# A change to a kernel

A Trainium2 kernel in raw Bass. Each change is traced through the code before it is run; then its result is given, and at the end why.

## The inputs

From the reference program:

~~~python
kernel_name = 'mk_flamingo_gated_d2_seqx_r8_46d15c'
~~~

The reference program's inputs, by name, type and shape:

~~~text
x: float32 [2, 256, 128]
ctx_1024: float32 [2, 512, 128]
mask_1x1xSxS2_bk0: bool [1, 1, 256, 512]
mask_BxSxS2_bk1: bool [2, 256, 512]
g_xattn: float32 [2]
g_ffn: float32 [2]
L0_xattn_Wq: float32 [128, 128]
L0_xattn_bq: float32 [128]
L0_xattn_Wk: float32 [128, 128]
L0_xattn_bk: float32 [128]
L0_xattn_Wv: float32 [128, 128]
L0_xattn_bv: float32 [128]
L0_xattn_Wo: float32 [128, 128]
L0_xattn_bo: float32 [128]
L0_ffn_weight: float32 [128, 128]
L1_xattn_W_Q: float32 [1024, 128]
L1_xattn_b_Q: float32 [1024]
L1_xattn_W_K: float32 [1024, 128]
L1_xattn_b_K: float32 [1024]
L1_xattn_W_V: float32 [1024, 128]
L1_xattn_b_V: float32 [1024]
L1_xattn_W_out: float32 [128, 1024]
L1_xattn_b_out: float32 [128]
L1_ffn_Wg: float32 [128, 32]
L1_ffn_W1: float32 [32, 128, 64]
L1_ffn_W2: float32 [32, 64, 128]
L1_ffn_W3: float32 [32, 128, 64]
L1_ffn_Ws1: float32 [128, 128]
L1_ffn_Ws2: float32 [128, 128]
L1_ffn_Ws3: float32 [128, 128]
~~~

## The kernel

This version passes the check below. Parts that the changes do not touch are left out, as marked.

~~~python
import concourse.bass as bass
from concourse import mybir
from contextlib import ExitStack
F32 = mybir.dt.float32
F32R = mybir.dt.float32r
BF16 = mybir.dt.bfloat16
U8 = mybir.dt.uint8
ALU = mybir.AluOpType
ACT = mybir.ActivationFunctionType
X = mybir.AxisListType.X
P = 128
B, SQ, SK = 2, 256, 512
TOK = B * SQ
NT = TOK // P
NC = B * SK // P
NQ = SQ // P
# ... lines 17 to 23 left out
EXPERTS, HID, TOP = 32, 64, 4
CAP = 4 * TOK * TOP // EXPERTS
PAIRS = EXPERTS // 2
# ... lines 27 to 31 left out
NKQ = 3
class Block:
    def __init__(self, m, layer, b, g, first):
        self.m, self.layer, self.b, self.g, self.first = m, layer, b, g, first
# ... lines 36 to 38 left out
        self.end = first + self.units
# ... lines 40 to 43 left out
        self.out_at = self.copy_at + (0 if last else 1)
def make_blocks():
    blocks, first = [], 0
    for layer in range(2):
        for b in range(B):
            for g in range((4, 8)[layer]):
                blocks.append(Block(len(blocks), layer, b, g, first))
                first = blocks[-1].end
    return blocks
BLOCKS = make_blocks()
TOTAL = BLOCKS[-1].end
EXPERTS_AT = TOTAL - 1
QUADS = PAIRS // 2
STEPS = QUADS + 1
# ... lines 58 to 65 stand in the diff
TWO_BANKS_AT = 60
def make_plan():
    before = [("k", 0), ("kn", 0), ("ln", 0, 0), ("q", 0), ("qn", 0)]
    plan = {1: [("v0", 0)]}
    for k in BLOCKS[8:]:
        early = 1 if k.m == 10 else 0
        plan.setdefault(k.first - early - (14 if k.m == 9 else 13 if k.g or k.b else 15), []).append(("k", k.m))
        plan.setdefault(k.first - early - (12 if k.m < 10 else 11), []).append(("q", k.m))
    for n, name in enumerate(("kn", "qn", "v0")):
        plan.setdefault(LN01_AT + 7 + 2 * n, []).append((name, 1))
    for two in range(8):
        for half in range(2):
            plan.setdefault(BLOCKS[8 + 2 * two].first - 4 + 4 * half, []).append(("v1", two, half))
    plan.setdefault(21, []).append(("turn_fw",))
    plan.setdefault(LN01_AT + 5, []).append(("ln", 0, 1))
    for k in (BLOCKS[3], BLOCKS[7]):
        plan.setdefault(k.out_at, []).append(("out", k.b))
    for b in range(B):
        for o, job in ((1, ("turn_x", b)), (3, ("rotate", b)), (7, ("turn_xq", b)), (9, ("ffn", b)),
                       (14, ("ln", 2, b))):
            plan.setdefault(Y_DONE[0, b] + o, []).append(job)
    after = {}
    for o, name in ((4, "ln"), (6, "logits"), (12, "rank"), (14, "turn_gate")):
        for b in range(B):
            job = (name, 3, b) if name == "ln" else (name, b)
            if b:
                after.setdefault(LATE_JOBS[name], []).append(job)
# ... lines 93 to 99 left out
    for j in order:
        if j in before or j == ("logits", 1):
            i = {"k": 0, "kn": 1, "ln": 2, "logits": 2, "q": 3, "qn": 0}[j[0]]
# ... lines 103 to 111 left out
    after = {o: tuple(js) for o, js in after.items()}
    return before, plan, after, number, place, highs
BEFORE, PLAN, AFTER, NUMBER, PLACE, HIGHS = make_plan()
SECOND_BANK = next(j for j in PLACE if PLACE[j] == (1, 1))
# ... lines 116 to 142 left out
def unit(u):
    k = [k for k in BLOCKS if k.first <= u < k.end][0]
    return (k, *divmod(u - k.first, NQ))
def build(nc, a, out):
    ctx = ExitStack()
    with ctx:
        def sb(name, shape, dt=F32):
            return ctx.enter_context(nc.sbuf_tensor(name, shape, dt))
        def sem(name):
            return ctx.enter_context(nc.semaphore(name))
        bank = [ctx.enter_context(nc.psum_tensor(f"bank{i}", [P, 512], F32)) for i in range(8)]
        score_bank = [bank[0], bank[1], bank[6]]
        turn_bank = bank[2:4]
        mix_bank, y_bank = bank[4], bank[7]
        turn_bank0 = [bank[2], bank[3], bank[7]]
        job_banks = [bank[5], bank[6], bank[7], bank[3]]
        u_bank, v_bank, moe_bank = (bank[0], bank[2]), (bank[1], bank[3], bank[5]), (bank[4], bank[7])
# ... lines 160 to 169 left out
        x_sb = sb("x_sb", [P, NT, P])
        xn = sb("xn", [P, NT, P])
# ... lines 172 to 174 left out
        stats = sb("stats", [P, NT, 6])
        mv = sb("mv", [P, NT, 2])
        veps = sb("veps", [P, NT])
        rstd = sb("rstd", [P, NT])
# ... lines 179 to 221 left out
        fcol = sb("fcol", [P, 4])
        xq = sb("xq", [P, NQ, P])
        xqT = sb("xqT", [P, SQ])
        qs = sb("qs", [P, 3, NQ])
        gateT = [xqT[0:EXPERTS, :], xq[0:EXPERTS, :, :].rearrange("p t c -> p (t c)")]
        wg = sb("wg", [P, EXPERTS])
        we2 = sb("we2", [P, HALVES, P])
        m0_u8 = we2[:, 4:6, :].rearrange("p e c -> p (e c)").bitcast(U8).rearrange("p (t k) -> p t k", t=NQ)
        m1_u8 = we2[:, 0:4, :].rearrange("p e c -> p (e c)").bitcast(U8).rearrange("p (b t k) -> p b t k", b=B, t=NQ)
        lg = sb("lg", [P, NQ])
        ls = sb("ls", [P, NQ])
        lr = sb("lr", [P, NQ])
        top8 = sb("top8", [P, NQ, 8])
        room = sb("room", [P, NQ])
# ... lines 236 to 241 stand in the diff
        early = w1_early[:, :, :, :, :].rearrange("p g n i c -> p (g n i c)")
        def w1_part(n, g):
            return (w1_early if g < 4 else w1_late)[:, g % 4, n, :, :]
        def w1_values(n, g):
            return (w1_early if g < 4 else w1_late)[:, g % 4:g % 4 + 2, n, 2, :]
        flat = probsT[:, :, :, :, :].rearrange("p a h k q -> p (a h k q)")
        silu = flat[:, 2048:3072].rearrange("p (i t) -> p i t", i=2)
        hidT = masked
        gate_rows = [flat[:, c + 2 * SQ * i:c + 2 * SQ * (i + 1)] for c in (3072, 7168) for i in range(2)]
        q1_flat = q1[:, :, :, :, :].rearrange("p s h n q -> p (s h n q)")
        hid_high, hid_low = (q1_flat[:, 6 * SQ * i:6 * SQ * (i + 1)].rearrange("p (i t) -> p i t", i=RING) for i in range(2))
        yT = tmp[:, :, :].rearrange("p t c -> p (t c)")
        low_flat = k1_low[:, :, :].rearrange("p i k -> p (i k)")
        query_flat = q1_split[:, :, :, :].rearrange("p i n q -> p (i n q)")
# ... lines 256 to 268 left out
        late_ready = sem("late_ready")
# ... lines 270 to 273 left out
        dve_step = sem("dve_step")
# ... lines 275 to 290 left out
        job_done = sem("job_done")
        job_free = [sem("job_free0"), sem("job_free1"), sem("logits_free"), sem("first_q_free")]
        half_done = sem("half_done")
        high_ready = sem("high_ready")
        split_step = sem("split_step")
        ctx_split = sem("ctx_split")
        k_staged = [sem("k_staged0"), sem("k_staged1")]
        q_staged = [sem("q_staged0"), sem("q_staged1")]
        stacked0 = [sem(f"stacked0_{i}") for i in range(4)]
        val_ready = sem("val_ready")
        w1_split = sem("w1_split")
        x1_high_ready = sem("x1_high_ready")
        k_stacked = [sem(f"k_stacked{i}") for i in range(NKQ)]
        q_stacked = [sem(f"q_stacked{i}") for i in range(NKQ)]
        q0_ready = sem("q0_ready")
        y_used = sem("y_used")
        bias_scaled = sem("bias_scaled")
# ... lines 308 to 313 stand in the diff
        gate_loaded = [sem(f"gate_loaded{i}") for i in range(GATE_SLOTS)]
        u_ready = sem("u_ready")
        v_ready = sem("v_ready")
        silu_ready = sem("silu_ready")
        prod_ready = sem("prod_ready")
        hid_ready = sem("hid_ready")
        high_hid_ready = sem("high_hid_ready")
        low_hid_ready = sem("low_hid_ready")
        last_low_ready = sem("last_low_ready")
        weights_split = sem("weights_split")
        yT_ready = sem("yT_ready")
        y_turned = sem("y_turned")
        down_done = sem("down_done")
        stored = sem("stored")
# ... lines 328 to 335 left out
        def jobs_done(groups):
            return 1 + max(n for j, n in NUMBER.items() if (j[0] in ("k", "q") and j[1] - 16 in groups)
                           or (j[0] == "v1" and 2 * j[1] - 8 in groups))
        def freed(job):
            return job_free[PLACE[job][0]], PLACE[job][1] + 1
# ... lines 341 to 345 left out
        def _(sp):
# ... lines 347 to 352 left out
            sp.dma_start(x_sb[:, NQ:NT, :], a["x"][:, NQ:NT, :]).then_inc(ld["x1"], 16)
# ... lines 354 to 356 left out
            def stage_k0(b):
                sp.wait_ge(*freed(("kn", b)))
                for low, src in ((0, k1_high[:, b, :]), (1, k1_low[:, b, :])):
                    sp.dma_start(staged_k[b, :, low::2, :].bitcast(F32),
                                 src.bitcast(F32).unsqueeze(1).to_broadcast([P, 2, SK])).then_inc(k_staged[b], 16)
            def stage_q0(b):
                sp.wait_ge(*freed(("qn", b)))
                for low in range(2):
                    sp.dma_start(staged_q[b, :, 2 * low:2 * low + 2, :].bitcast(F32),
                                 q1_split[:, b, low, :].bitcast(F32).unsqueeze(1).to_broadcast([P, 2, SQ])).then_inc(q_staged[b], 16)
# ... lines 367 to 384 left out
            sp.wait_ge(late_ready, 3)
# ... lines 386 to 399 left out
            def stack_k(k):
                i, s = k.m % 2, k.m % NKQ
                sp.wait_ge(*freed(("k", k.m)))
# ... lines 403 to 406 left out
            def stack_q(k):
                i, s = k.m % 2, k.m % NKQ
                sp.wait_ge(*freed(("q", k.m)))
                sp.wait_ge(scored, BLOCKS[k.m - NKQ].end)
                for h in range(2):
                    sp.dma_start(q1[own[h], s, h, :, :].bitcast(F32),
                                 q1_split[own[h], i, 0, :].bitcast(F32).unsqueeze(1).to_broadcast([64, 2, SQ])).then_inc(q_stacked[s], 16)
                    sp.dma_start(q1_both[own[1 - h], s, h, :].bitcast(F32),
                                 q1_split[own[h], i, 1, :].bitcast(F32)).then_inc(q_stacked[s], 16)
            for t in sorted(PLAN):
                for j in PLAN[t]:
                    if j[0] in ("k", "q") and BLOCKS[j[1]].layer == 1:
                        (stack_k if j[0] == "k" else stack_q)(BLOCKS[j[1]])
                        n = j[1] - PIECES_FROM
                        if j[0] == "q" and 0 <= n < 9:
                            w, name, part = (we1, we3, we2)[n % 3], ("we1", "we3", "we2")[n % 3], EXPERT_PIECES[n // 3]
                            sp.wait_ge(job_done, NUMBER["out", B - 1] + 1)
# ... lines 424 to 439 left out
            sp.wait_ge(job_done, jobs_done(range(8)))
            for b in range(B):
                sp.wait_ge(*freed(("turn_gate", b)))
# ... lines 443 to 450 left out
        def _(pool):
            late = [0]
            def publish_late(ins):
                late[0] += 1
                ins.then_inc(late_ready, 1)
                pool.wait_ge(late_ready, late[0])
            def rstd_of(n, b):
# ... lines 458 to 461 left out
                if (n, b) in BY_POOL:
                    pool.wait_ge(rstd_ready, LN[n, b] + 1)
                    for i in ts:
                        pool.tensor_scalar(xn[:, i, :], x_sb[:, i, :], mv[:, i, 0:1], rstd[:, i:i + 1],
                                           ALU.subtract, ALU.mult).then_inc(xn_by_pool, 1)
            def norm(u):
                pool.wait_ge(recipped, u + 1)
                p = probs[:, u % NP, :]
                pool.tensor_scalar(p, p, rsum[:, u % NCOL:u % NCOL + 1], 1.0, ALU.mult, ALU.mult).then_inc(normed, 1)
            splits = [0]
            def split(high, low, full, ready):
                splits[0] += 1
                pool.tensor_scalar(high, full, 1.0, 1.0, ALU.mult, ALU.mult).then_inc(split_step, 1)
# ... lines 475 to 487 left out
            def split_weights(n):
# ... lines 489 to 492 left out
                elif n < 12:
                    pool.wait_ge(job_done, jobs_done(range(4)))
# ... lines 495 to 497 left out
                else:
                    pool.wait_ge(job_done, jobs_done(range(8)))
# ... lines 500 to 518 left out
            pool.tensor_scalar(mask0[:, :, :], m0_u8[:, :, :], FAR, -FAR, ALU.mult, ALU.add).then_inc(mask_ready[0], 1)
            pool.wait_ge(fw_ready, 1)
            publish_late(pool.memset(val[:, 1:NV, :, :], 0.0))
            def values(b, g):
                if b:
                    pool.wait_ge(mixed, g + 1)
                pool.wait_ge(*freed(("v0", b)))
                cols_of = [x[:, :, :].rearrange("p k (h j c) -> p k h j c", h=4, j=4)[:, :, :, g, :] for x in (val[:, g, :, :], v_flat)]
                pool.tensor_scalar(cols_of[0], cols_of[1], 1.0, 1.0, ALU.mult, ALU.mult).then_inc(val_ready, 1)
            def scale_bias(layer):
# ... lines 529 to 531 left out
                pool.tensor_scalar(bo[:, :], bo[:, :], tanh_g[:, layer:layer + 1], 1.0, ALU.mult, ALU.mult).then_inc(bias_scaled, 1)
            def add_bias(layer, b):
# ... lines 534 to 536 left out
                pool.tensor_tensor(x, x, (bo0, bo1)[layer][:, :].unsqueeze(1).to_broadcast([P, NQ, P]), ALU.add).then_inc(biased, 1)
            for t in range(-LEAD, TOTAL):
# ... lines 539 to 566 left out
                if t >= 12 and t % 2 == 0 and t < 12 + 2 * B * NQ:
                    pool.wait_ge(ld["m1"], 16)
                    b, i = divmod((t - 12) // 2, NQ)
                    pool.tensor_scalar(mask1[:, b, i, :], m1_u8[:, b, i, :], -FAR, 0.0, ALU.mult,
                                       ALU.add).then_inc(mask_ready[1], 1)
                if t == TOTAL // 2 + 8:
                    pool.wait_ge(normed, t + LEAD - 2)
                    publish_late(pool.memset(ones32[:, :], 1.0))
                    publish_late(pool.memset(ones_b[:, :], 1.0))
                    publish_late(pool.affine_select(out=before_b[:, :], in_=ones_b[:, :], compare_op=ALU.is_gt,
# ... lines 577 to 584 left out
        def _(act):
# ... lines 586 to 588 left out
            def exp(u):
# ... lines 590 to 595 left out
                act.activation(probs[:, u % NP, :], masked[:, u % NS, :], ACT.Exp, scale=-1.0,
                               bias=neg_max[:, c:c + 1], accum_out=sums[:, c:c + 1]).then_inc(exped, 1)
# ... lines 598 to 606 left out
            def mix_copy(k):
                n = mixes(k)
                act.wait_ge(mixed, k.m + 1)
                if n in (3, 4):
                    act.wait_ge(job_done, NUMBER["out", n - 3] + 1)
                elif n > 4:
                    act.wait_ge(projected_out, n - 4)
                bias = bv1[:, k.g:k.g + 1] if k.layer else bv0[:, 0:1]
                act.activation(mixT[:, n % 2, :], mix_bank[:, 0:SQ], ACT.Identity, bias=bias).then_inc(mix_copied, 1)
            def job(j):
                name, n = j[0], NUMBER[j]
                if name in ("v0", "v1", "ffn", "rank", "rotate", "out"):
                    return
                job_bank, free = job_banks[PLACE[j][0]], job_free[PLACE[j][0]]
                act.wait_ge(job_done, n + 1)
                if name in ("k", "q"):
# ... lines 623 to 625 left out
                    if k.layer == 0:
                        high, sign, bias = ((high_q, lo_q, minus_bq0), (high_k, lo_k, minus_bk0))[name == "k"]
                        act.wait_ge(minus_ready, 2)
                        act.activation(high, job_bank[:, 0:cols], ACT.Identity, bias=bias[:, 0:1],
                                       scale=sign[:, 0:1]).then_inc(high_ready, 1)
                        return
                    bias = (bq1, bk1)[name == "k"]
# ... lines 633 to 641 left out
                    act.activation(high, job_bank[:, 0:cols], ACT.Identity, bias=bias[:, row]).then_inc(high_ready, 1)
                elif name == "kn":
                    act.activation(k1_high[:, j[1], :], job_bank[:, :], ACT.Identity, bias=bk0[:, 0:1]).then_inc(high_ready, 1)
                elif name == "qn":
                    act.activation(q1_split[:, j[1], 0, :], job_bank[:, 0:SQ], ACT.Identity, bias=bq0[:, 0:1]).then_inc(high_ready, 1)
                elif name == "ln":
                    ts = ln_tiles(*j[1:])
                    c = slice(ts[0] * P, (ts[-1] + 1) * P)
                    if j[1] == 2:
                        act.activation(x1_high[:, c], job_bank[:, 0:SQ], ACT.Copy).then_inc(x1_high_ready, 1)
                    elif j[1] == 3:
                        act.activation(xnT[:, 0, c], job_bank[:, 0:SQ], ACT.Copy).then_inc(half_done, 1)
                        act.activation(x1_high[:, c], job_bank[:, 0:SQ], ACT.Copy).then_inc(x1_high_ready, 1)
                    else:
                        act.activation(xnT[:, j[1] % 3, c], job_bank[:, 0:SQ], ACT.Copy).then_inc(free, 1)
                elif name == "turn_x":
                    act.activation(xnT[:, 1, j[1] * SQ:(j[1] + 1) * SQ], job_bank[:, 0:SQ], ACT.Copy).then_inc(free, 1)
                elif name == "turn_fw":
                    act.activation(fwT[:, :], job_bank[:, 0:P], ACT.Copy).then_inc(free, 1)
# ... lines 661 to 667 stand in the diff
                        ins.then_inc(*((free, 1) if t == NQ - 1 else (half_done, 1)))
                elif name == "turn_gate":
                    act.activation(gateT[j[1]], job_bank[0:EXPERTS, 0:SQ], ACT.Copy).then_inc(free, 1)
            act.wait_ge(warm_ready, 1)
            act.activation(warm[:, :], warm[:, :], ACT.Exp)
            act.wait_ge(ld["cols"], 16)
            for j in BEFORE:
                job(j)
            act.activation(tanh_g[:, :], gates[:, :], ACT.Tanh).then_inc(tanh_ready, 1)
            def attend(t):
                for k in BLOCKS:
                    if t == k.copy_at and (k.layer or k.g == 3):
                        mix_copy(k)
                for j in PLAN.get(t - 1, ()):
# ... lines 682 to 686 left out
            for t in range(-LEAD, EXPERTS_AT):
                attend(t)
                if t == EXPERTS_AT - 1:
                    act.activation(warm[:, :], warm[:, :], ACT.Silu)
# ... lines 691 to 701 left out
            for b in range(B):
                for p in range(HALVES):
                    e, n = b * STEPS + p // 2, b * HALVES + p
                    if b == 0 and p % 2 == 0:
                        attend(EXPERTS_AT + p)
                        attend(EXPERTS_AT + p + 1)
                    for j in AFTER.get(n - 1, ()):
                        if j not in (("ln", 3, 1), ("logits", 1)):
                            job(j)
                    if p % 2 == 0:
                        wide = 2 * SQ if p < PAIRS else SQ
                        act.wait_ge(u_ready, e + 1)
                        if e >= 2:
                            act.wait_ge(hid_ready, e - 1)
# ... lines 716 to 722 stand in the diff
                    if n == HALVES + 7:
                        copy_y(0)
            high_hid(2 * STEPS - 1)
            copy_y(1)
        @block.vector
        def _(dve):
            steps = [0]
            def step(ins):
                steps[0] += 1
                ins.then_inc(dve_step, 1)
                dve.wait_ge(dve_step, steps[0])
            def steps_of(instructions):
                for ins in instructions:
                    steps[0] += 1
                    ins.then_inc(dve_step, 1)
                dve.wait_ge(dve_step, steps[0])
            def ln_stats(n, b):
                ts = ln_tiles(n, b)
                steps_of([dve.bn_stats(stats[:, t, :], x_sb[:, t, :]) for t in ts])
                steps_of([dve.bn_aggr(mv[:, t, :], stats[:, t, :]) for t in ts])
                cols = slice(ts[0], ts[-1] + 1)
                dve.tensor_scalar(veps[:, cols], mv[:, cols, 1], LN_EPS, None, ALU.add).then_inc(var_ready, 1)
            def ln_norm(n, b):
                dve.wait_ge(rstd_ready, LN[n, b] + 1)
                for t in ln_tiles(n, b):
                    dve.tensor_scalar(xn[:, t, :], x_sb[:, t, :], mv[:, t, 0:1], rstd[:, t:t + 1],
                                      ALU.subtract, ALU.mult).then_inc(xn_ready, 1)
            def add_y(layer, b, gate):
                x = x_sb[:, NQ * b:NQ * b + NQ, :]
                y = (job_banks[PLACE["out", b][0]][:, 0:SQ] if layer == 0 else moe_bank[0][:, 0:SQ] if layer == 2
                     else y_bank[:, b * SQ:b * SQ + SQ]).rearrange("p (t c) -> p t c", c=P)
                used, n = freed(("out", b)) if layer == 0 else (y_used, 2 * layer + b - 1)
                if layer < 2:
                    dve.wait_ge(biased, (1, 2, 3, 4)[2 * layer + b])
                dve.scalar_tensor_tensor(out=x, in0=y, scalar=tanh_g[:, gate:gate + 1], in1=x,
                                         op0=ALU.mult, op1=ALU.add).then_inc(used, 1)
                dve.wait_ge(used, n)
            def mask_max(u):
# ... lines 761 to 766 left out
                dve.tensor_tensor_reduce(out=masked[:, u % NS, :], in0=score_bank[score_home(u)][:, :], in1=mask,
                                         scale=-float(k.depth) ** -0.5, scalar=3.0e38, op0=ALU.add, op1=ALU.min,
                                         accum_out=neg_max[:, c:c + 1]).then_inc(maxed, 1)
            def recip(u):
# ... lines 771 to 774 left out
                dve.reciprocal(rsum[:, c:c + 1], sums[:, c:c + 1]).then_inc(recipped, 1)
# ... lines 776 to 784 left out
            def job(j):
                name, n = j[0], NUMBER[j]
                job_bank, free = job_banks[PLACE[j][0]], job_free[PLACE[j][0]]
                if name == "v0":
                    dve.wait_ge(job_done, n + 1)
# ... lines 790 to 792 left out
                elif name in ("kn", "qn"):
                    dve.wait_ge(high_ready, HIGHS[j])
                    if name == "kn":
                        low, bank_in, bias, high = k1_low[:, j[1], :], job_bank[:, :], bk0, k1_high[:, j[1], :]
                    else:
                        low, bank_in, bias, high = q1_split[:, j[1], 1, :], job_bank[:, 0:SQ], bq0, q1_split[:, j[1], 0, :]
                    dve.scalar_tensor_tensor(out=low, in0=bank_in, scalar=bias[:, 0:1], in1=high.bitcast(F32),
                                             op0=ALU.add, op1=ALU.subtract).then_inc(free, 1)
                elif name == "v1":
                    two, half = j[1:]
                    dve.wait_ge(job_done, n + 1)
# ... lines 804 to 807 left out
                elif name == "ln" and j[1] >= 2:
# ... lines 809 to 811 left out
                elif name in ("k", "q"):
                    k = BLOCKS[j[1]]
                    i, row = k.m % 2, slice(k.g, k.g + 1)
                    if k.layer == 0:
                        dve.wait_ge(high_ready, HIGHS[j])
                        if name == "k":
                            dve.scalar_tensor_tensor(out=k0[:, 0, :], in0=job_bank[:, :], scalar=bk00[:, 0:1], in1=high_k.bitcast(F32),
                                                     op0=ALU.add, op1=ALU.add).then_inc(free, 1)
# ... lines 820 to 824 left out
                    if name == "k":
# ... lines 826 to 829 left out
                        low, bank_in, bias, high = k1_low[:, i, :], job_bank[:, :], bk1, k1_high[:, k.m % NKQ, :]
                    else:
# ... lines 832 to 835 left out
                        low, bank_in, bias, high = q1_split[:, i, 1, :], job_bank[:, 0:SQ], bq1, q1_split[:, i, 0, :]
                    dve.scalar_tensor_tensor(out=low, in0=bank_in, scalar=bias[:, row], in1=high.bitcast(F32),
                                             op0=ALU.add, op1=ALU.subtract).then_inc(free, 1)
            def query0(h):
                i, r = PLACE["q", 0][0], slice(32 * h, 32 * h + 32)
                ins = dve.scalar_tensor_tensor(out=q0[r, 0, h, :], in0=job_banks[i][r, 0:SQ], scalar=bq00[r, 0:1],
                                               in1=high_q[r, :].bitcast(F32), op0=ALU.add, op1=ALU.add)
                ins.then_inc(q0_ready if h < 3 else job_free[i], 1)
            def quantise(b, part):
                j = ("rotate", b)
                i, n = PLACE[j][0], NUMBER[j]
                raw = job_banks[i][:, 0:SQ].rearrange("p (t c) -> p t c", c=P)
                ts = slice(NQ * b, NQ * b + NQ)
                rounder = 1.5 * 2.0 ** 23
                if part == 0:
                    dve.wait_ge(job_done, n + 1)
                    dve.wait_ge(rstd_ready, LN[1, b] + 1)
                    step(dve.scalar_tensor_tensor(out=raw[:, :, 0], in0=mv[:, ts, 0], scalar=-float(P) ** 0.5, in1=raw[:, :, 0],
                                                  op0=ALU.mult, op1=ALU.add))
                    step(dve.tensor_reduce(qs[:, 0, :], raw, X, ALU.max, apply_absolute_value=True))
                    step(dve.scalar_tensor_tensor(out=qs[:, 1, :], in0=qs[:, 0, :], scalar=1.0 / 7.0, in1=rstd[:, ts],
                                                  op0=ALU.mult, op1=ALU.mult))
                    step(dve.tensor_scalar(qs[:, 1, :], qs[:, 1, :], 1e-5 / 7.0, None, ALU.max))
                    step(dve.reciprocal(qs[:, 2, :], qs[:, 1, :]))
                    step(dve.tensor_tensor(qs[:, 2, :], qs[:, 2, :], rstd[:, ts], ALU.mult))
                else:
                    steps_of([dve.tensor_scalar(tmp[:, t, :], raw[:, t, :], qs[:, 2, t:t + 1], rounder, ALU.mult, ALU.add)
                              for t in range(NQ)])
                    dve.tensor_scalar(tmp[:, :, :], tmp[:, :, :], rounder + 7.0, -rounder, ALU.min, ALU.add).then_inc(job_free[i], 1)
                    dve.wait_ge(*freed(j))
                    for t in range(NQ):
                        dve.tensor_scalar(xq[:, t, :], tmp[:, t, :], -8.0, qs[:, 1, t:t + 1], ALU.max, ALU.mult).then_inc(xq_ready, 1)
            def ternary(part):
                if part == 0:
                    dve.wait_ge(ld["fw"], 16)
                    step(dve.tensor_reduce(fcol[:, 0:1], fw[:, :], X, ALU.add, apply_absolute_value=True))
                    step(dve.tensor_scalar(fcol[:, 1:2], fcol[:, 0:1], 1.0 / P, 1e-5, ALU.mult, ALU.max))
                    step(dve.reciprocal(fcol[:, 2:3], fcol[:, 1:2]))
                elif part == 1:
                    steps_of([dve.tensor_scalar(fq[:, :], fw[:, :], fcol[:, 2:3], None, ALU.mult),
                              dve.tensor_scalar(fs[:, 1, :], fw[:, :], fcol[:, 2:3], -0.5, ALU.mult, ALU.is_lt)])
                elif part == 2:
                    step(dve.scalar_tensor_tensor(out=fs[:, 0, :], in0=fq[:, :], scalar=0.5, in1=fs[:, 1, :],
                                                  op0=ALU.is_gt, op1=ALU.subtract))
                    dve.tensor_scalar(fq[:, :], fs[:, 0, :], fcol[:, 1:2], None, ALU.mult).then_inc(fw_ready, 1)
            def feed_forward(b, o):
                if o == 0:
                    dve.wait_ge(job_done, NUMBER["out", b] + 1)
                    dve.wait_ge(tanh_ready, 1)
                    add_y(0, b, 0)
                if o == 1:
                    ln_stats(1, b)
                if o in (4, 5):
                    quantise(b, o - 4)
                if o == 10:
                    j = ("ffn", b)
                    n = NUMBER[j]
                    job_bank, free = job_banks[PLACE[j][0]], job_free[PLACE[j][0]]
                    dve.wait_ge(job_done, n + 1)
                    x = x_sb[:, NQ * b:NQ * b + NQ, :]
                    dve.scalar_tensor_tensor(out=x, in0=job_bank[:, 0:SQ].rearrange("p (t c) -> p t c", c=P),
# ... lines 897 to 902 stand in the diff
                    add_y(1, b, 1)
                if o == 1:
# ... lines 905 to 928 stand in the diff
                    step(dve.tensor_tensor(run[:, :, :], run[:, :, :], equal[:, :, :], ALU.mult))
                    step(dve.tensor_tensor(sel[:, :, :], run[:, :, :], above[:, :, :], ALU.add))
                    dve.tensor_copy(sel_b[:, NQ * b:NQ * b + NQ, :], sel[:, :, :]).then_inc(sel_ready, 1)
                if o == (12 if b else 13):
                    j = ("rank", b)
                    n = NUMBER[j]
# ... lines 935 to 944 stand in the diff
            for dst, bias, sign in ((minus_bk0, bk00, lo_k), (minus_bq0, bq00, lo_q)):
                dve.tensor_scalar(dst[:, :], bias[:, :], sign[:, 0:1], None, ALU.mult).then_inc(minus_ready, 1)
            ln_norm(0, 0)
            dve.wait_ge(late_ready, 2)
            for j in BEFORE[:-1]:
                job(j)
                if j[0] == "kn":
                    for part in range(3):
                        ternary(part)
            dve.wait_ge(mask_ready[0], 1)
            mask_max(0)
            job(BEFORE[-1])
            query0(2)
            mask_max(1)
# ... lines 959 to 976 left out
            def multiply(e):
# ... lines 978 to 982 left out
                dve.tensor_tensor(v, v, silu[:, e % 2, :], ALU.mult).then_inc(prod_ready, 1)
            def hidden(e):
# ... lines 985 to 987 left out
                if e % STEPS == QUADS:
                    dve.wait_ge(silu_ready, e + 1)
                    dve.wait_ge(v_ready, e + 1)
                    dve.tensor_tensor(hidT[:, i, 0:SQ], v[:, 0:SQ], silu[:, e % 2, 0:SQ], ALU.mult).then_inc(hid_ready, 1)
# ... lines 992 to 994 left out
                dve.tensor_tensor(hidT[:, i, :], v[:, :], gate_rows[n % GATE_SLOTS],
                                  ALU.mult).then_inc(hid_ready, 1)
            for b in range(B):
                for p in range(HALVES):
                    e, n = b * STEPS + p // 2, b * HALVES + p
                    for j in AFTER.get(n, ()) + AFTER.get(n - 1, ()):
                        if (j in AFTER.get(n, ())) == (j == ("ln", 3, 1)):
                            job(j)
                    for o in LATE_ROUTER.get(n, ()):
# ... lines 1004 to 1023 left out
        def _(pe):
            def turn_tiles(dst, tiles, rows=P):
                for t, src in enumerate(tiles):
                    ins = pe.transpose(dst[0:rows, t * P:t * P + P], src, ident[:, :])
                return ins
# ... lines 1029 to 1032 left out
            def job(j):
                name, (i, before) = j[0], PLACE[j]
                job_bank = job_banks[i]
# ... lines 1036 to 1039 left out
                if name in ("k", "q"):
                    k = BLOCKS[j[1]]
                    if k.layer == 1:
                        pe.wait_ge(w1_split, k.g + 1)
                        high, low = (w1_part(n, k.g)[:, 0 if name == "q" else 1, :] for n in range(2))
                        if name == "q":
                            pe.wait_ge(*freed(("ln", 2, k.b)))
                            c = slice(k.b * SQ, k.b * SQ + SQ)
                            ins = three(job_bank[:, 0:SQ], high, low, x1_high[:, c], x1_low[:, c])
                        else:
                            pe.wait_ge(ctx_split, 2 * k.b + 2)
                            c = slice(k.b * SK, k.b * SK + SK)
                            ins = three(job_bank[:, :], high, low, ctx_high[:, c], ctx_low[:, c])
                        ins.then_inc(job_done, 1)
                        return
                    pe.wait_ge(ld["w00"], 16)
                    if name == "q":
                        pe.wait_ge(*freed(("ln", 0, 0)))
                        ins = pe.matmul(job_bank[:, 0:SQ], w00T[:, 0, :], xnT[:, 0, 0:SQ], start=True, stop=True)
                    else:
                        pe.wait_ge(ld["ctx0"], 16)
                        ins = pe.matmul(job_bank[:, :], w00T[:, 1, :], ctxT[:, 0:SK], start=True, stop=True)
                elif name == "kn":
                    pe.wait_ge(ld["w0"], 16)
                    pe.wait_ge(ld[f"ctx{j[1]}"], 16)
                    ins = pe.matmul(job_bank[:, :], w0T[:, 1, :], ctxT[:, j[1] * SK:j[1] * SK + SK], start=True, stop=True)
                elif name == "qn":
                    pe.wait_ge(*freed(("ln", 0, j[1])))
                    ins = pe.matmul(job_bank[:, 0:SQ], w0T[:, 0, :], xnT[:, 0, j[1] * SQ:j[1] * SQ + SQ], start=True, stop=True)
                elif name == "v0":
                    pe.wait_ge(ld["w0v"], 16)
                    for i in range(NK):
                        c = (j[1] * NK + i) * P
                        ins = pe.matmul(job_bank[:, i * P:i * P + P], ctxT[:, c:c + P], w0T[:, 2, :], start=True, stop=True)
                elif name == "v1":
# ... lines 1075 to 1078 left out
                    for i in range(2):
                        c = (b * NK + 2 * half + i) * P
                        ins = three(job_bank[:, i * SQ:(i + 1) * SQ], ctx_high[:, c:c + P], ctx_low[:, c:c + P],
                                    w1_values(0, g), w1_values(1, g))
                elif name == "ln":
                    pe.wait_ge(*normed_rows(*j[1:]))
                    ins = turn_tiles(job_bank, [xn[:, t, :] for t in ln_tiles(*j[1:])])
                elif name == "out":
                    pe.wait_ge(mix_copied, j[1] + 1)
                    for t in range(NQ):
                        ins = pe.matmul(job_bank[:, t * P:t * P + P], mixT[:, (j[1] + 1) % 2, t * P:t * P + P], w0T[:, 3, :],
                                        start=True, stop=True)
                elif name == "turn_x":
                    pe.wait_ge(*freed(("out", j[1])))
                    ins = turn_tiles(job_bank, [x_sb[:, t, :] for t in ln_tiles(1, j[1])])
                elif name == "rotate":
                    pe.wait_ge(ld["had"], 16)
                    pe.wait_ge(*freed(("turn_x", j[1])))
                    b = j[1]
                    for t in range(NQ):
                        c = b * SQ + t * P
                        ins = pe.matmul(job_bank[:, t * P:t * P + P], xnT[:, 1, c:c + P], had[:, :], start=True, stop=True)
                elif name == "turn_xq":
                    pe.wait_ge(xq_ready, NQ * (j[1] + 1))
                    ins = turn_tiles(job_bank, [xq[:, t, :] for t in range(NQ)])
                elif name == "turn_fw":
                    pe.wait_ge(fw_ready, 1)
                    ins = turn_tiles(job_bank, [fq[:, :]])
                elif name == "ffn":
                    pe.wait_ge(*freed(("turn_fw",)))
                    pe.wait_ge(*freed(("turn_xq", j[1])))
                    for t in range(NQ):
                        ins = pe.matmul(job_bank[:, t * P:t * P + P], xqT[:, t * P:t * P + P], fwT[:, :], start=True, stop=True)
                elif name == "logits":
# ... lines 1113 to 1116 left out
                    for t in range(NQ):
                        c = j[1] * SQ + t * P
                        ins = pe.matmul(job_bank[:, t * EXPERTS:(t + 1) * EXPERTS], xnT[:, 0, c:c + P], wg[:, :],
                                        start=True, stop=True)
                elif name == "rank":
                    pe.wait_ge(sel_ready, j[1] + 1)
                    for i in range(NQ):
                        t = j[1] * NQ + i
                        for s in range(t + 1):
                            ins = pe.matmul(job_bank[:, i * EXPERTS:(i + 1) * EXPERTS],
                                            (before_b if s == t else ones_b)[:, :], sel_b[:, s, :],
                                            start=(s == 0), stop=(s == t))
                else:
                    pe.wait_ge(wgt_ready, j[1] + 1)
                    ins = turn_tiles(job_bank, [wgt[:, t, :] for t in range(NQ)], rows=EXPERTS)
                ins.then_inc(job_done, 1)
            def scores(u):
# ... lines 1134 to 1138 left out
                elif score_home(u) == 2:
                    pe.wait_ge(*freed(("kn", 0)))
                if k.layer == 0:
                    if k.m == 0:
                        pe.wait_ge(*freed(("k", 0)))
                        if h < 3:
                            pe.wait_ge(q0_ready, h + 1)
                        else:
                            pe.wait_ge(*freed(("q", 0)))
# ... lines 1148 to 1150 left out
                else:
                    pe.wait_ge(late_ready, 6)
# ... lines 1153 to 1168 left out
            def mix(k):
# ... lines 1170 to 1175 left out
                if k.layer == 0:
                    pe.wait_ge(val_ready, k.m + 1)
                    v = val[:, k.g, :, :]
                    first, last = k.g == 0, k.g == k.groups - 1
                else:
                    two, odd = divmod(k.m - 8, 2)
                    for half in range(2):
                        pe.wait_ge(*freed(("v1", two, half)))
                    v = val1[:, two % NV1, :, odd * P:odd * P + P]
                    first = last = True
                if first and k.m:
                    pe.wait_ge(mix_copied, mixes(k) - 1)
                w = k.width
                for i in range(NK):
                    for h in range(k.heads):
                        ins = pe.matmul(mix_bank[w * h:w * h + w, 0:SQ], v[:, i, w * h:w * h + w],
                                        probsT[:, k.m % 2, h, i, :], start=(first and i == 0), stop=(last and i == NK - 1))
                ins.then_inc(mixed, 1)
            def project_out(k):
# ... lines 1195 to 1202 left out
                for t in range(NQ):
                    c = k.b * SQ + t * P
                    ins = pe.matmul(y_bank[:, c:c + P], mixT[:, n % 2, t * P:t * P + P],
                                    w1_out[:, k.g, :], start=(k.g == 0 and t == 0),
                                    stop=(k.g == k.groups - 1), skip_group_check=True)
                ins.then_inc(projected_out, 1)
# ... lines 1209 to 1211 left out
            pe.wait_ge(late_ready, 1)
            keep_busy(4)
            for j in BEFORE:
                if j[0] == "ln":
                    pe.wait_ge(ld["ident"], 16)
                job(j)
                keep_busy({"kn": 1, "ln": 1, "qn": 2}.get(j[0], 0))
# ... lines 1219 to 1234 left out
            def up(e, which, out, ready):
                b, d = divmod(e, STEPS)
                c = slice(b * SQ, b * SQ + SQ)
                if b == 0:
                    pe.wait_ge(weights_split, 3 * d + which + 1)
                if which == 0 and e >= 2:
                    pe.wait_ge(silu_ready, e - 1)
                if which == 1 and e >= 3:
                    pe.wait_ge(hid_ready, e - 2)
                for i, p in enumerate(range(2 * d, min(2 * d + 2, HALVES))):
                    ins = three(out[e % len(out)][:, i * SQ:(i + 1) * SQ], expert_part(0, which, p), expert_part(1, which, p),
                                x1_high[:, c], x1_low[:, c])
                ins.then_inc(ready, 1)
            def down(e):
                b, d = divmod(e, STEPS)
# ... lines 1250 to 1256 stand in the diff
                pe.wait_ge(*((low_hid_ready, e + 1) if e < 2 * STEPS - 2 else (last_low_ready, e + 3 - 2 * STEPS)))
                y = moe_bank[b][:, 0:SQ]
                for i, p in enumerate(range(2 * d, min(2 * d + 2, HALVES))):
                    high, low = (hid[:, e % RING, i * SQ:(i + 1) * SQ] for hid in (hid_high, hid_low))
                    w_high, w_low = expert_part(0, 2, p), expert_part(1, 2, p)
                    pe.matmul(y, w_high, high, start=(p == 0), stop=False, skip_group_check=True)
                    pe.matmul(y, w_low, high, start=False, stop=False, skip_group_check=True)
                    ins = pe.matmul(y, w_high, low, start=False, stop=(p == PAIRS), skip_group_check=True)
                ins.then_inc(down_done, 1)
            def turn_y(b):
                pe.wait_ge(yT_ready, b + 1)
                if b:
                    pe.wait_ge(y_used, 3)
                turn_tiles(moe_bank[0], [tmp[:, t, :] for t in range(NQ)]).then_inc(y_turned, 1)
            for b in range(B):
                for p in range(HALVES):
# ... lines 1273 to 1275 left out
                    if n == 0:
                        pe.wait_ge(maxed, TOTAL)
                        pe.wait_ge(*freed(("ln", 3, 0)))
# ... lines 1279 to 1290 left out
                    for j in AFTER.get(n, ()):
                        if j == ("ln", 3, 1):
                            pe.wait_ge(*freed(("logits", 0)))
# ... lines 1294 to 1298 left out
def lay_out(inputs, np):
    f = {n: np.asarray(v) for n, v in inputs.items()}
    new = {}
    new["x"] = f["x"].reshape(NT, P, P).transpose(1, 0, 2)
# ... lines 1303 to 1363 left out
~~~

## The check

Each version is built for the chip and then run in the instruction-level simulator with its race detector on. The run must end, and the outputs must be finite and agree with the reference within bounds. A version can fail by a data race, a semaphore race, a deadlock, NaN or inf, wrong values, a read of memory that it has not written, or a refusal by the build. The simulator fills memory that was never written with NaN and refuses most reads of bytes that still belong to an earlier tile.

## Change 1, to the kernel above

~~~diff
--- before.py
+++ after.py
@@ -58,8 +58,8 @@
 LN01_AT = 6
 L1_AT = BLOCKS[8].first
 Y_DONE = {(k.layer, k.b): k.out_at + 1 for k in BLOCKS if k.g == k.groups - 1}
-LATE_JOBS = {"ln": 7, "logits": 8, "rank": 14, "turn_gate": 15}
-LATE_ROUTER = {3: (0, 1), 5: (3,), 9: (6,), 10: (8, 9, 10), 13: (12,)}
+LATE_JOBS = {"ln": 7, "logits": 8, "rank": 12, "turn_gate": 14}
+LATE_ROUTER = {3: (0, 1), 5: (3,), 9: (6, 10), 12: (11,), 13: (12,)}
 HIDDEN_AT = {e: (e,) for e in range(2 * STEPS)}
 HIDDEN_AT.update({STEPS: (), STEPS + 1: (STEPS,), STEPS + 2: (STEPS + 1,), STEPS + 3: (STEPS + 2, STEPS + 3)})
 JOB_BANKS = 4
@@ -236,6 +236,10 @@
         sel_b = sb("sel_b", [P, NT, EXPERTS], BF16)
         ex, sc, above, equal, run, sel, kept = (small[:, 64 * i:64 * i + 64].rearrange("p (t e) -> p t e", t=NQ) for i in range(7))
         wgt = small[:, 4 * P - 64:4 * P].rearrange("p (t e) -> p t e", t=NQ)
+        late_ex, late_inv, late_above, late_equal, late_sc = (
+            bank[7][:, 64 * i:64 * i + 64].rearrange("p (t e) -> p t e", t=NQ) for i in range(1, 6))
+        late_top = bank[7][:, 384:384 + 8 * NQ].rearrange("p (t e) -> p t e", t=NQ)
+        late_sum = bank[7][:, 448:448 + NQ]
         ones32 = sb("ones32", [P, EXPERTS])
         ones_b = sb("ones_b", [P, P], BF16)
         before_b = sb("before_b", [P, P], BF16)
@@ -308,6 +312,8 @@
         biased = sem("biased")
         xq_ready = sem("xq_ready")
         lmax_ready = sem("lmax_ready")
+        late_exped = sem("late_exped")
+        late_sc_ready = sem("late_sc_ready")
         sel_ready = sem("sel_ready")
         wgt_ready = sem("wgt_ready")
         gate_staged = sem("gate_staged")
@@ -661,7 +667,15 @@
                 elif name == "turn_xq":
                     act.activation(xqT[:, :], job_bank[:, 0:SQ], ACT.Copy).then_inc(free, 1)
                 elif name == "logits":
-                    act.wait_ge(lmax_ready, j[1] + 1)
+                    if j[1]:
+                        act.wait_ge(sel_ready, 2)
+                        for t in range(NQ):
+                            logit = job_bank[:, t * EXPERTS:(t + 1) * EXPERTS]
+                            act.activation(late_ex[:, t, :], logit, ACT.Silu, bias=lg[:, t:t + 1])
+                            ins = act.activation(late_inv[:, t, :], logit, ACT.Silu, scale=-1.0, bias=ls[:, t:t + 1])
+                        ins.then_inc(late_exped, 1)
+                        return
+                    act.wait_ge(lmax_ready, 1)
                     for t in range(NQ):
                         ins = act.activation(ex[:, t, :], job_bank[:, t * EXPERTS:(t + 1) * EXPERTS], ACT.Exp,
                                              bias=lg[:, t:t + 1], accum_out=ls[:, t:t + 1])
@@ -716,7 +730,7 @@
                         act.activation(silu[:, e % 2, 0:wide], u_bank[e % 2][:, 0:wide], ACT.Silu).then_inc(silu_ready, 1)
                         if n + 1 == LATE_JOBS["ln"]:
                             job(("ln", 3, 1))
-                        if n == LATE_JOBS["logits"]:
+                        if n == LATE_JOBS["logits"] + 2:
                             job(("logits", 1))
                         for done in HIDDEN_AT.get(e - 1, ()):
                             high_hid(done)
@@ -897,6 +911,34 @@
                                              scalar=tanh_g[:, 2:3], in1=x, op0=ALU.mult, op1=ALU.add).then_inc(free, 1)
                     dve.wait_ge(*freed(("ffn", b)))
                     ln_stats(2, b)
+            def late_selection(o):
+                logits = job_banks[PLACE["logits", 1][0]][:, 0:NQ * EXPERTS].rearrange("p (t e) -> p t e", e=EXPERTS)
+                fourth = top8[:, :, TOP - 1:TOP].to_broadcast([P, NQ, EXPERTS])
+                if o == 6:
+                    dve.wait_ge(job_done, NUMBER["logits", 1] + 1)
+                    steps_of([dve.max(late_top[:, t, :], logits[:, t, :]) for t in range(NQ)])
+                    first = late_top[:, :, 0]
+                    steps_of([dve.tensor_copy(top8[:, :, :], late_top),
+                              dve.tensor_scalar(lg[:, :], first, -1.0, -1.0, ALU.mult, ALU.add),
+                              dve.tensor_scalar(ls[:, :], first, 1.0, 1.0, ALU.mult, ALU.add)])
+                    steps_of([dve.tensor_tensor(late_above, logits, fourth, ALU.is_gt),
+                              dve.tensor_tensor(late_equal, logits, fourth, ALU.is_equal)])
+                if o == 10:
+                    step(dve.tensor_reduce(room[:, :], late_above, X, ALU.add))
+                    dve.wait_ge(late_ready, 9)
+                    steps_of([dve.tensor_tensor_scan(run[:, t, :], ones32[:, :], late_equal[:, t, :], room[:, t:t + 1],
+                                                     ALU.mult, ALU.add) for t in range(NQ)])
+                    step(dve.scalar_tensor_tensor(out=run[:, :, :], in0=run[:, :, :], scalar=float(TOP), in1=late_equal,
+                                                  op0=ALU.is_le, op1=ALU.mult))
+                    dve.tensor_tensor(sel_b[:, NQ:NT, :], run[:, :, :], late_above, ALU.add).then_inc(sel_ready, 1)
+                if o == 11:
+                    dve.wait_ge(late_exped, 1)
+                    step(dve.reciprocal(sc[:, :, :], late_inv))
+                    step(dve.tensor_tensor(late_ex, late_ex, sc[:, :, :], ALU.mult))
+                    step(dve.tensor_reduce(late_sum, late_ex, X, ALU.add))
+                    step(dve.reciprocal(lr[:, :], late_sum))
+                    dve.tensor_tensor(late_sc, late_ex, lr[:, :].unsqueeze(2).to_broadcast([P, NQ, EXPERTS]),
+                                      ALU.mult).then_inc(late_sc_ready, 1)
             def router(b, o):
                 if o == 0:
                     dve.wait_ge(projected_out, 8 * b + 8)
@@ -905,24 +947,26 @@
                     ln_stats(3, b)
                 if o == 3 and b:
                     ln_norm(3, b)
-                if o == 7 - b:
+                if b:
+                    late_selection(o)
+                if o == 7 and not b:
                     dve.wait_ge(job_done, NUMBER["logits", b] + 1)
                     job_bank = job_banks[PLACE["logits", b][0]]
                     logits = job_bank[:, 0:NQ * EXPERTS].rearrange("p (t e) -> p t e", e=EXPERTS)
                     dve.tensor_reduce(lg[:, :], logits, X, ALU.max, negate=True).then_inc(lmax_ready, 1)
-                if o == 8:
+                if o == 8 and not b:
                     dve.wait_ge(late_ready, 9)
                     dve.wait_ge(*freed(("logits", b)))
                     step(dve.reciprocal(lr[:, :], ls[:, :]))
                     step(dve.tensor_tensor(sc[:, :, :], ex[:, :, :], lr[:, :].unsqueeze(2).to_broadcast([P, NQ, EXPERTS]), ALU.mult))
                     steps_of([dve.max(top8[:, t, :], sc[:, t, :]) for t in range(NQ)])
                 fourth = top8[:, :, TOP - 1:TOP].to_broadcast([P, NQ, EXPERTS])
-                if o == 9:
+                if o == 9 and not b:
                     steps_of([dve.tensor_tensor(above[:, :, :], sc[:, :, :], fourth, ALU.is_gt),
                               dve.tensor_tensor(equal[:, :, :], sc[:, :, :], fourth, ALU.is_equal)])
                     step(dve.tensor_reduce(lg[:, :], above[:, :, :], X, ALU.add))
                     step(dve.tensor_scalar(room[:, :], lg[:, :], -1.0, float(TOP), ALU.mult, ALU.add))
-                if o == 10:
+                if o == 10 and not b:
                     steps_of([dve.tensor_tensor_scan(run[:, t, :], ones32[:, :], equal[:, t, :], 0.0, ALU.mult, ALU.add)
                               for t in range(NQ)])
                     step(dve.tensor_tensor(run[:, :, :], run[:, :, :], room[:, :].unsqueeze(2).to_broadcast([P, NQ, EXPERTS]), ALU.is_le))
@@ -935,10 +979,15 @@
                     job_bank, free = job_banks[PLACE[j][0]], job_free[PLACE[j][0]]
                     dve.wait_ge(job_done, n + 1)
                     rank = job_bank[:, 0:NQ * EXPERTS].rearrange("p (t e) -> p t e", e=EXPERTS)
-                    dve.scalar_tensor_tensor(out=kept[:, :, :], in0=rank, scalar=float(CAP), in1=sel[:, :, :],
+                    dve.scalar_tensor_tensor(out=kept[:, :, :], in0=rank, scalar=float(CAP),
+                                             in1=sel_b[:, NQ:NT, :] if b else sel[:, :, :],
                                              op0=ALU.is_lt, op1=ALU.mult).then_inc(free, 1)
                     dve.wait_ge(*freed(("rank", b)))
-                    dve.tensor_tensor(wgt[:, :, :], kept[:, :, :], sc[:, :, :], ALU.mult).then_inc(wgt_ready, 1)
+                    if b:
+                        dve.wait_ge(late_sc_ready, 1)
+                        dve.tensor_tensor(wgt[:, :, :], late_sc, kept[:, :, :], ALU.mult).then_inc(wgt_ready, 1)
+                    else:
+                        dve.tensor_tensor(wgt[:, :, :], kept[:, :, :], sc[:, :, :], ALU.mult).then_inc(wgt_ready, 1)
             dve.wait_ge(ld["x0"], 16)
             ln_stats(0, 0)
             dve.wait_ge(ld["cols"], 16)
@@ -1250,7 +1299,7 @@
                 if e == 0:
                     pe.wait_ge(mix_copied, mixes(BLOCKS[-1]))
                 if d == 0 and b:
-                    pe.wait_ge(*freed(("logits", 1)))
+                    pe.wait_ge(wgt_ready, 2)
                 if b == 0:
                     pe.wait_ge(weights_split, 3 * d + 3)
                 pe.wait_ge(high_hid_ready, e + 1)
~~~

### Trace

1. Hunks in order.
 - `LATE_JOBS`: rank 14→12, turn_gate 15→14. `LATE_ROUTER`: n=9 runs o=6,10; n=12 runs o=11; n=13 keeps o=12.
 - New views of `bank[7]`: columns 64–127 `late_ex`, 128–191 `late_inv`, 192–255 `late_above`, 256–319 `late_equal`, 320–383 `late_sc`, 384–399 `late_top`, 448–449 `late_sum`.
 - Semaphores `late_exped`, `late_sc_ready`.
 - ACT logits job, b=1: waits `sel_ready` 2, four Silu activations, one increment, returns without `free` or `half_done`.
 - ACT calls that job at n=10 instead of 8.
 - DVE `late_selection` replaces the b=1 parts of o=6,8,9,10; the b=0 parts are guarded by `not b`.
 - The rank step takes `sel_b[:, NQ:NT, :]` and `late_sc` for b=1.
 - PE `down` waits `wgt_ready` 2 instead of `freed(("logits", 1))`.

2. Arithmetic of the Silu pair. `lg = -first - 1` and `ls = first + 1`, where first is the row maximum m. With z = l − m − 1 ≤ −1, `late_ex` = silu(z) = z·σ(z) and `late_inv` = silu(−z) = −z·σ(−z). Since −z ≥ 1, `late_inv` is at least about 0.73, so the reciprocal is safe. The product is −σ(z)/σ(−z) = −e^z. `late_sum` is a negative sum no closer to zero than −e^−1, and multiplying by its reciprocal cancels the sign. The result is the softmax. The bias is a per-partition column `lg[:, t:t + 1]`, a legal operand.

3. Selection. Top-8 is taken from logits rather than from softmax values; softmax is monotone, so the fourth value marks the same experts. `room` = count above. The scan computes state = 1·state + equal from `room`, giving count-above plus tie index. `is_le` 4.0, times equal, keeps ties that fit; adding `late_above` gives 0/1. Example with three above and two ties: scan 4 then 5, the first tie kept. The old form compared the tie index with 4 − count, which is the same test.

4. PSUM operands. The Trainium skill says a VectorE instruction may take at most one tensor input from PSUM, a second reading as zeros. Checks: `late_above` reads logits (PSUM) with `top8` (SBUF), which is why `late_top` is copied. Scan: `ones32` SBUF, `late_equal` PSUM, scalar `room` SBUF. The `run` update: SBUF with `late_equal`. `sel_b`: `run` with `late_above`. `late_ex * sc`: one PSUM. `late_sc`: `late_ex` with `lr`. `kept`: rank PSUM with `sel_b` SBUF. `wgt`: `late_sc` PSUM with `kept` SBUF. Every one has a single PSUM tensor input. All writes into PSUM are F32. The bf16 `sel_b` is in SBUF. No GpSimd touches these views.

5. Is bank 7 free of other owners? `("logits", 1)` maps to index 2, that is `job_banks[2]` = bank[7], columns 0–63, disjoint from the late views. Other names of bank 7 are `y_bank` and `moe_bank[1]`. `y_bank` is last read at `add_y(1, 1, 1)` in router o=0, n=3, by DVE, which waits on `used` afterwards. The late views are written by DVE from n=9. `moe_bank[1]` is written first by `down(9)`, after `wgt_ready` 2. The printed tail of that chain is `dve.tensor_tensor(wgt..., late_sc, kept...).then_inc(wgt_ready, 1)`, the last read of any late view. This wait is stronger than the removed one, and `free` is no longer incremented for that job.

6. Do two engines meet in bank 7? PE writes logits; DVE waits `job_done`. DVE o=6 and o=10 touch the bank, with `dve_step` waits between, ending with the instruction that increments `sel_ready`. ACT waits `sel_ready` 2, then reads and writes. DVE returns at o=11 after `late_exped` 1. PE returns at `down(9)`. So owners alternate with a wait at each change. u and v banks are 0–3 and 5; `moe_bank[0]` is 4.

7. Only the fourth activation increments `late_exped`. Can the first three be unfinished? The Trainium skill states ScalarE is a strict FIFO; all four run on it and the increment belongs to the last. The old logits path likewise had `free` on the last while DVE read both halves of `ex`, so this ordering is the one the b=0 path still relies on.

8. Small shared buffers. `lg`, `ls`: ACT read and wrote them for b=0 and DVE waited `freed(("logits", 0))` before going on; the b=1 writes come later on DVE. `top8`, `room`, `run`, `lr`, `sc`: DVE only, with stepped instructions since the b=0 reads. The b=0 `wgt` read of `sc` has no wait of its own right after it, but many waited DVE steps precede the `sc` write at n=12. `wgt` against the PE transpose of b=0: `turn_gate` 0 precedes rank 1 in the job numbers, and DVE waits rank 1's `job_done`. `sel_b` half 1 is disjoint from half 0.

9. Missing increments. `("logits", 1)` no longer gives `logits_free` its second count. Index 2 holds `("ln", 0, 0)` and `("logits", 1)` by the printed map; the only printed waiter on the second was in `down`, replaced. The fourth `half_done` count also vanishes; it came after `("ln", 3, 1)`, so no printed consumer needs it. The lines that wait on `half_done` are left out; nothing printed asks for it.

10. Deadlock, with numbers. PE logits at n=8 → DVE o=6,10 at n=9 (`late_ready` 9 comes from Pool, waited before by b=0) → ACT n=10, after Silu e=5 → DVE o=11 at n=12 → PE rank at n=12 needs `sel_ready` 2 from n=9 → DVE o=12 at n=13 waits rank → PE turn_gate at n=14 waits `wgt_ready` 2 → ACT copies at n=15. Formerly ACT at n=8 waited on DVE at n=9, and DVE at n=13 waited on PE at n=14, both forward waits; the new links point backward. One doubt: does DVE before n=9's router need ACT work placed after the logits job? That work is `high_hid(4)` at n=10, while `high_hid(3)` comes at n=8. DVE at n≤9 handles e ≤ 4 for `multiply`; the exact placement is left out, but ACT at n=10 has already issued Silu for e=5. Nothing printed closes a cycle.

11. Does the order of jobs change? Offsets 7, 8, 12, 14 keep ln, logits, rank, turn_gate in that order, so the `job_done` order is kept as far as printed lines show. n=10 is even, so the call inside `if p % 2 == 0` is reached exactly once.

12. Weighing. The riskiest new access is ACT writing `late_ex` and `late_inv` into bank 7 beside DVE's use; `act.wait_ge(sel_ready, 2)` and `dve.wait_ge(late_exped, 1)` close it, and `pe.wait_ge(wgt_ready, 2)` closes PE's reuse. No fault was found; what remains is the unseen pipeline lines. The forecast is a pass.

Verdict before the run: it passes the check (chance of passing: 83 in 100).

### Result

The version passed the check. It also gave the right result on a Trainium2 chip.

## Why change 1 passed

A near version failed with a data race:

~~~text
PsumBankConflict: PSUM bank conflict (core 0): Activation READ(bank7) and the earlier DVE WRITE(bank7) both use PSUM bank 7, partitions 0-31, and nothing orders them: the earlier instruction is DVE instruction #614 and engine Activation is only synchronized with DVE instructions through #612.
Prior Instruction I-3346 : DVE TensorTensor out=[dt.float32@bank7_set+256:[[512, 128], [1, 64]]] in=[dt.float32@bank7_set:[[512, 128], [1, 64]], dt.float32@top8_set+3:[[16, 128], [8, 2], [0, 32]]] op=AluOpType.is_equal  update:S[dve_step]++1
[cut]
~~~

From that version to this one (the hunks that bear on the fault; 3 others are left out):

~~~diff
--- before.py
+++ after.py
@@ -668,6 +668,6 @@
                     act.activation(xqT[:, :], job_bank[:, 0:SQ], ACT.Copy).then_inc(free, 1)
                 elif name == "logits":
-                    act.wait_ge(lmax_ready, 3 if j[1] else 1)
                     if j[1]:
+                        act.wait_ge(sel_ready, 2)
                         for t in range(NQ):
                             logit = job_bank[:, t * EXPERTS:(t + 1) * EXPERTS]
@@ -918,8 +919,7 @@
                     steps_of([dve.max(late_top[:, t, :], logits[:, t, :]) for t in range(NQ)])
                     first = late_top[:, :, 0]
-                    copied_top = dve.tensor_copy(top8[:, :, :], late_top)
-                    dve.tensor_scalar(lg[:, :], first, -1.0, -1.0, ALU.mult, ALU.add).then_inc(lmax_ready, 1)
-                    dve.tensor_scalar(ls[:, :], first, 1.0, 1.0, ALU.mult, ALU.add).then_inc(lmax_ready, 1)
-                    step(copied_top)
+                    steps_of([dve.tensor_copy(top8[:, :, :], late_top),
+                              dve.tensor_scalar(lg[:, :], first, -1.0, -1.0, ALU.mult, ALU.add),
+                              dve.tensor_scalar(ls[:, :], first, 1.0, 1.0, ALU.mult, ALU.add)])
                     steps_of([dve.tensor_tensor(late_above, logits, fourth, ALU.is_gt),
                               dve.tensor_tensor(late_equal, logits, fourth, ALU.is_equal)])
~~~

The easiest place to break is bank 7 between `job_done` for the second logits and the four Silu activations. DVE works in that bank first (`late_top`, `late_above`, `late_equal`), beside logits that ACT must read.

In the near version ACT waited `lmax_ready` 3. That count is one from batch 0 plus two from the `lg` and `ls` writes. DVE then went on to write `late_above` and `late_equal` in the same bank. The message names such a pair: DVE `is_equal` at `bank7_set+256`, which is `late_equal` (64 × 4 columns), #614, against an ACT read with ordering only through #612, likely the `ls` instruction.

The passing version uses `act.wait_ge(sel_ready, 2)`. The second count comes from `dve.tensor_tensor(sel_b[:, NQ:NT, :], run[:, :, :], late_above, ALU.add).then_inc(sel_ready, 1)`, issued after `dve_step` waits cover every earlier bank-7 access. DVE returns to the late views only behind `late_exped`, and PE reuses the bank as `moe_bank[1]` behind `wgt_ready` 2.

The deciding rule is on a skill page and matches the message: two engines may not use one PSUM bank and 32-partition quadrant at once, even in different columns, so they need a semaphore.

The trace in hindsight. Step 6 decided it: `sel_ready` 2 comes with DVE's last bank-7 access of the selection, so ACT cannot meet the `late_equal` write that the near version's run caught. Two sentences of the trace are false, though the pass shows neither did harm. Step 5's list of bank 7's other names leaves out `turn_bank0`, whose last entry is `bank[7]`. Step 9 calls the wait in `down` the only printed waiter on the second `logits_free` count, but the old `if o == 8:` block ran `dve.wait_ge(*freed(("logits", b)))` for batch 1 too; the new `and not b` takes that waiter away. Step 7 leans on "a strict FIFO", which the skill page states of the queue; it does not spell out completion of the first three activations. Step 5's bank index, step 8's job order, step 9's `half_done` waiters and step 10's DVE placement rest partly on left-out lines. The message confirms bank 7 for the logits; the pass settles the doubts over waiters and cycles for this build, and the chip run gave the right result.

To carry over. When a change parks scratch data in a PSUM bank that also holds data another engine reads, check that the reader's wait covers the producer's last access to that bank before the reader's turn, not just the last value the reader needs.
